# A change to a kernel

A Trainium2 kernel in raw Bass. Each change is traced through the code before it is run; then its result is given, and at the end why.

## The inputs

From the reference program:

~~~python
kernel_name = 'mk_recurrent_d1_jaxref_r8_9edaf7'
_drawn_inputs = setup_inputs
def setup_inputs(seed: int=0):
    np.random.seed(seed)
    _w = jnp.asarray
    def _L0_attn_setup():
        import jax, jax.numpy as jnp
        import numpy as np
        import math
        B, S, D = (1, 256, 512)
        H, KV, HD = (32, 8, 128)
        GROUPS = H // KV
        SYS_LEN, IMG_LEN = (35, 72)
        ENH, SUP = (1.5, 0.5)
        ROPE_BASE = 10000.0
        def _rope_cos_sin(seq_len, dtype):
            inv_freq = 1.0 / ROPE_BASE ** (jnp.arange(0, HD, 2, dtype=jnp.float32) / HD)
            pos = jnp.arange(seq_len, dtype=jnp.float32)
            freqs = pos[:, None] * inv_freq[None, :]
            emb = jnp.concatenate([freqs, freqs], axis=-1)
            return (jnp.cos(emb).astype(dtype), jnp.sin(emb).astype(dtype))
        def _rotate_half(x):
            x1, x2 = (x[..., :HD // 2], x[..., HD // 2:])
            return jnp.concatenate([-x2, x1], axis=-1)
        key = jax.random.key(seed)
        ks = jax.random.split(key, 5)
        scale = 0.02
        return {'hidden_states': jax.random.normal(ks[0], (B, S, D), dtype=jnp.float32), 'wq': jax.random.normal(ks[1], (H * HD, D), dtype=jnp.float32) * scale, 'wk': jax.random.normal(ks[2], (KV * HD, D), dtype=jnp.float32) * scale, 'wv': jax.random.normal(ks[3], (KV * HD, D), dtype=jnp.float32) * scale, 'wo': jax.random.normal(ks[4], (D, H * HD), dtype=jnp.float32) * scale}
    _L0_attn_in = _L0_attn_setup()
    def _L0_ffn_setup():
        import jax, jax.numpy as jnp
        import numpy as np
        LORA_SCALE = 16.0 / jnp.sqrt(16.0)
        TOP_K = 2
        key = jax.random.key(seed)
        k1, k2, k3, k4 = jax.random.split(key, 4)
        B_, S, D, O, E, R = (4, 256, 512, 512, 4, 16)
        x = jax.random.normal(k1, (B_, S, D), dtype=jnp.float32)
        router_w = jax.random.normal(k2, (E, D), dtype=jnp.float32) * 0.02
        A = jax.random.normal(k3, (E, R, D), dtype=jnp.float32) * 0.02
        B = jax.random.normal(k4, (O,), dtype=jnp.float32)
        B = jax.random.normal(k4, (E, O, R), dtype=jnp.float32) * 0.02
        return {'x': x, 'router_w': router_w, 'A': A, 'B': B}
    _L0_ffn_in = _L0_ffn_setup()
    _d = {'L0_attn_hidden_states': _L0_attn_in['hidden_states'], 'L0_attn_wq': _L0_attn_in['wq'], 'L0_attn_wk': _L0_attn_in['wk'], 'L0_attn_wv': _L0_attn_in['wv'], 'L0_attn_wo': _L0_attn_in['wo'], 'L0_ffn_router_w': _L0_ffn_in['router_w'], 'L0_ffn_A': _L0_ffn_in['A'], 'L0_ffn_B': _L0_ffn_in['B']}
    _x0 = _d['L0_attn_hidden_states']
    _d['L0_attn_hidden_states'] = jax.random.normal(jax.random.fold_in(jax.random.key(seed), 1), (8, 256, 512), dtype=_x0.dtype)
    del _x0
    return _d
def setup_inputs(seed=0):
    import zlib
    import numpy as np
    out = dict(_drawn_inputs(seed))
    spreads = {}
    factors = {'L0_attn_wq': 8.0,
     'L0_attn_wk': 8.0,
     'L0_attn_wv': 8.0,
     'L0_attn_wo': 8.0,
     'L0_ffn_router_w': 8.0,
     'L0_ffn_A': 8.0,
     'L0_ffn_B': 8.0}
    for name, (base, spread) in spreads.items():
        noise = np.random.default_rng([zlib.crc32(name.encode()), seed]).standard_normal(out[name].shape)
        drawn = base * np.exp(spread * noise) if base else spread * noise
        out[name] = jnp.asarray(drawn.astype(out[name].dtype))
    for name, factor in factors.items():
        out[name] = (out[name] * factor).astype(out[name].dtype)
    return out
~~~

## The kernel

This version passes the check below. Parts that the changes do not touch are left out, as marked.

~~~python
from contextlib import ExitStack
import numpy as np
import concourse.bass as bass
from concourse import mybir
F32 = mybir.dt.float32
F32R = mybir.dt.float32r
ALU = mybir.AluOpType
ACT = mybir.ActivationFunctionType
AX = mybir.AxisListType
P = 128
BATCHES, SEQ, DM = 8, 256, 512
HEADS, KV_HEADS, HD = 32, 8, 128
GROUP = HEADS // KV_HEADS
EXPERTS, RANK = 4, 16
# ... lines 15 to 18 left out
TOKENS = BATCHES * SEQ
TILES = TOKENS // P
BLOCK = 2 * SEQ
BLOCKS = TOKENS // BLOCK
BLOCK_TILES = BLOCK // P
# ... lines 24 to 28 left out
WK, WQ, WV, WO = 0, 1, 5, 6
CHUNKS = 10
AR = EXPERTS * RANK + EXPERTS
ER = EXPERTS * RANK
T_COSQ, T_SINQ, T_COSK, T_SINK, T_MASK, T_RATIO, T_IDENT = 0, 256, 512, 768, 1024, 1280, 1408
T_COLS = 1536
K, H0, H1, H2, H3 = range(5)
KINDS = ["k", "h0", "h1", "h2", "h3"]
BUF = {K: 0, H0: 1, H1: 1, H2: 0, H3: 1}
V = 5
WRITTEN = 8
FINAL = UNITS - BLOCKS
LAST = UNITS - 1
# ... lines 42 to 44 left out
def build(nc, x, w_seq, a_r, b_t, tables, out):
# ... lines 46 to 49 left out
    with ctx:
        def sb(name, shape, dt=F32, scope=ctx):
            return scope.enter_context(nc.sbuf_tensor(name, shape, dt))
        def pb(name, shape):
            return ctx.enter_context(nc.psum_tensor(name, shape, F32))
        def sem(name):
            return ctx.enter_context(nc.semaphore(name))
# ... lines 57 to 59 left out
        x_sb = sb("x_sb", [P, TILES, DM], F32, x_scope)
# ... lines 61 to 76 left out
        b_raw = sb("b_raw", [P, DM])
# ... lines 78 to 82 left out
        w_hi = sb("w_hi", [P, CHUNKS, 512], F32R)
# ... lines 84 to 88 left out
        v_hi = sb("v_hi", [P, BLOCK_TILES, HD], F32R)
        v_lo = sb("v_lo", [P, BLOCK_TILES, HD], F32R)
# ... lines 91 to 94 left out
        v_T = sb("v_T", [P, BLOCK])
        tab = sb("tab", [P, T_COLS])
        raw = sb("raw", [P, 2, 512])
        row_min = sb("row_min", [P, 2, 4])
        row_sum = sb("row_sum", [P, 4])
        row_inv = sb("row_inv", [P, 4])
        zero = sb("zero", [P, 1])
# ... lines 102 to 107 stand in the diff
        pT_hi = sb("pT_hi", [P, 2, ROWS], F32R)
        pT_lo = sb("pT_lo", [P, 2, ROWS], F32R)
        ident = tab[:, T_IDENT:T_IDENT + P]
        bank_a = pb("bank_a", [P, 512])
        bank_b = pb("bank_b", [P, 512])
        pair = [pb("pair0", [P, 2, 512]), pb("pair1", [P, 2, 512])]
        pv_ps = pb("pv_ps", [P, 512])
# ... lines 115 to 124 stand in the diff
        land_in = [sem(f"land_in{c}") for c in range(len(landing))]
        ar_in = sem("ar_in")
        b_in = sem("b_in")
        bhi_done = sem("bhi_done")
        blo_done = sem("blo_done")
        gmhi_done = sem("gmhi_done")
        stat_done = sem("stat_done")
        aggr_done = sem("aggr_done")
# ... lines 133 to 138 stand in the diff
        xlo_done = sem("xlo_done")
        arhi_done = sem("arhi_done")
        ar_done = sem("ar_done")
        gate_step = sem("gate_step")
# ... lines 143 to 150 left out
        whi_done = sem("whi_done")
        zero_done = sem("zero_done")
        w_ready = [sem(f"w_ready{c}") for c in range(CHUNKS)]
# ... lines 154 to 161 left out
        vT_done = sem("vT_done")
        vhi_done = sem("vhi_done")
        v_ready = sem("v_ready")
# ... lines 165 to 178 left out
        o_done = sem("o_done")
# ... lines 180 to 184 left out
        X_FIRST = 2 * BLOCK_TILES
# ... lines 186 to 196 left out
        for what, _ in steps[len(places):]:
# ... lines 198 to 210 left out
        def wait_side(eng, uses):
            if uses > SIDE_X:
                eng.wait_ge(side_out, uses - SIDE_X)
            elif uses:
                eng.wait_ge(xlo_done, X_FIRST + uses)
# ... lines 216 to 218 left out
        block = ctx.enter_context(nc.Block())
        def is_unit(u, n):
            return isinstance(u, int) and u == n
        def value(eng, v):
            return v if isinstance(v, int) else eng.snap(v)
        def slots(eng, u):
            return {c: value(eng, 4 * u + c) for c in range(-3, 8)}
        def units(eng, u):
            return [value(eng, u + c) if c else u for c in range(4)]
        @block.sync
# ... lines 229 to 240 stand in the diff
            def load_chunk(g, c):
                before = (c - 2) % CHUNKS
                sp.wait_ge(w_ready[before], value(sp, g + 1 if c >= 2 else g))
                sp.dma_start(raw[:, c % 2, :], w_seq[value(sp, g * CHUNKS + c), :, :]).then_inc(raw_in[c % 2], 16)
# ... lines 245 to 253 left out
            for r in range(2):
                sp.wait_ge(gate_out[r], 16 * TILES // 2)
            def load_xg(t, s):
                for dst, src in zip(xg[s], (x_t, g_dram)):
                    sp.dma_start(dst, src[t, :, :]).then_inc(xg_in[s], 16)
# ... lines 259 to 277 left out
            sp.wait_ge(out_done, 16 * TILES)
        @block.gpsimd
        def _(pool):
# ... lines 281 to 284 left out
            def inverse_std(b, t=None):
                s = slice(BLOCK_TILES * b, BLOCK_TILES * (b + 1)) if t is None else slice(t, t + 1)
                n = BLOCK_TILES if t is None else 1
                pool.wait_ge(vareps_done, BLOCK_TILES + b if t is None else t + 1)
                nc.gpsimd.tensor_tensor(rstd[:, s], meanvar[:, s, 1], minus_half[:, 0:n], ALU.pow).then_inc(rstd_done, 1)
            def split(g, c):
                r = c % 2
                pool.wait_ge(raw_in[r], value(pool, 16 * (CHUNKS // 2 * g + c // 2 - 2)))
                nc.gpsimd.tensor_tensor(w_hi[:, c, :], raw[:, r, :], zero[:, 0:1].to_broadcast([P, 512]),
                                        ALU.add).then_inc(whi_done, 1)
                pool.wait_ge(whi_done, value(pool, CHUNKS * g + c + 1))
# ... lines 296 to 307 stand in the diff
            def add_residual(t, s):
# ... lines 309 to 347 stand in the diff
                    if c2 is not None:
                        sin_product(H1, c2)
                        sin_product(H2, c2)
                    if g_next is None and i > 0:
# ... lines 352 to 355 left out
                    if i == 2 and g_next is not None:
                        pool.wait_ge(proj_done[H2], old)
                        split(g_next, WQ + 2)
                        pool.wait_ge(proj_done[H3], old)
# ... lines 360 to 362 left out
                    if i == 1 and g_next is not None:
                        pool.wait_ge(proj_done[K], old)
                        split(g_next, WK)
                        pool.wait_ge(proj_done[H0], old)
                        split(g_next, WQ)
                    if c3 is not None:
                        sin_product(K, c3)
                        sin_product(H0, c3)
                    if i == 2 and g_next is not None:
                        pool.wait_ge(proj_done[V], old)
                        split(g_next, WV)
                    if g_next is None:
# ... lines 375 to 380 stand in the diff
            add_residual(TILES - 3, 1)
        def three_pass(dst, w, x0):
            for c in range(DC):
                for n, (a, xs) in enumerate(((0, xT_hi), (0, xT_lo), (1, xT_hi))):
                    mm = nc.tensor.matmul(dst, w(a, c), xs[:, c, bass.ds(x0, BLOCK)], start=(c == 0 and n == 0),
                                          stop=(c == DC - 1 and n == 2))
            return mm
        def turn_x(t, bank):
            nc.tensor.wait_ge(norm_done, t + 1)
            for c in range(DC):
                mm = nc.tensor.transpose(bank[:, c * P:(c + 1) * P], x_sb[:, t, c * P:(c + 1) * P], ident)
            mm.then_inc(xpose_done, 1)
        def pe_side(u, j, p):
# ... lines 394 to 400 left out
            tiles = max(0, 4 * u - 1)
# ... lines 402 to 404 left out
            t0 = BLOCK_TILES * i
# ... lines 406 to 409 left out
            elif what == "ar":
# ... lines 411 to 413 left out
                three_pass(o_ps[0:AR, :], lambda w, c: (ar_hi, ar_lo)[w][:, c, :], BLOCK * i).then_inc(side_ps, 1)
            elif what == "mt":
                for t in range(BLOCK_TILES):
                    mm = nc.tensor.transpose(o_ps[:, AR * t:AR * (t + 1)], mid_T[:, t * P:(t + 1) * P],
                                             ident[0:AR, 0:AR])
                mm.then_inc(side_ps, 1)
            elif what == "gt":
# ... lines 421 to 423 left out
                for t in range(BLOCK_TILES):
                    mm = nc.tensor.transpose(o_ps[0:ER, t * P:(t + 1) * P], mid[:, t0 + t, 0:ER], ident)
                mm.then_inc(side_ps, 1)
            else:
                t = i % BLOCK_TILES
                nc.tensor.matmul(o_ps[:, :], gm_T[:, t * P:(t + 1) * P], b_hi[:, :], start=True, stop=False)
                nc.tensor.matmul(o_ps[:, :], gm_T[0:ER, t * P:(t + 1) * P], b_lo, start=False, stop=True)\
                    .then_inc(side_ps, 1)
        def project(kind, bank, chunk, x0, weights):
# ... lines 433 to 441 stand in the diff
            k0, k1 = slice(SEQ * b, SEQ * b + P), slice(SEQ * b, SEQ * b + SEQ)
            late = slice(SEQ * b + P, SEQ * b + SEQ)
            for h in range(2):
                head = 2 * hp + h
# ... lines 446 to 448 left out
                for n, (a, k) in enumerate(((q_hi, k_hi), (q_hi, k_lo), (q_lo, k_hi))):
                    mm = nc.tensor.matmul(ps[:, h, 2 * P:], a[:, head, late], k[:, k1], start=(n == 0), stop=(n == 2))
            mm.then_inc(scores_done, 1)
        def turn_probs(j):
            ps = pair[j % 2]
            for h in range(2):
                for s in range(ROWS // P):
                    mm = nc.tensor.transpose(ps[:, h, s * P:(s + 1) * P], probs[:, j % 2, h, s * P:(s + 1) * P], ident)
            mm.then_inc(pT_ps, 1)
        def prob_value(j):
# ... lines 459 to 462 left out
            for i, (dst, v, kb, p, c) in enumerate(parts):
                mm = nc.tensor.matmul(dst, v[:, 2 * b + kb, :], p[:, :, c:c + (P if kb else SEQ)], start=(i == 0), stop=(i == 5))
            mm.then_inc(pv_done, 1)
        def output_heads(b, t, bank, heads):
            rows = slice(SEQ * b + P * t, SEQ * b + P * (t + 1))
            for h in heads:
                for i, (a, w) in enumerate(((attn_hi, w_hi), (attn_hi, w_lo), (attn_lo, w_hi))):
                    mm = nc.tensor.matmul(bank, a[:, h, rows], w[:, WO + h, :], start=(h == 0 and i == 0),
                                          stop=(h == GROUP - 1 and i == 2))
            return mm
        def bank_free(kind, count):
            nc.tensor.wait_ge(cos_done[kind], count)
# ... lines 475 to 479 left out
        def output_tile(b, t, attn, before, weights=None, uses=0):
# ... lines 481 to 489 left out
        def pe_unit(u):
            pe = nc.tensor
            first, last, ahead = is_unit(u, 0), is_unit(u, LAST), not (is_unit(u, LAST) or is_unit(u, LAST - 1))
# ... lines 493 to 564 left out
            if not last:
                if ahead:
                    bank_free(K, c3)
                else:
                    pe.wait_ge(vT_done, c2)
                turn_v()
            if not last:
                bank_free(*((H0, c3) if ahead else (H3, c2)))
# ... lines 573 to 615 stand in the diff
            pe_unit(LAST - 1)
            pe_unit(LAST)
            n = 4 * UNITS
            for t in range(2):
                output_heads(1, t, pair[0][:, t, :], range(0, 2))
            pe.wait_ge(attn_ready, n)
            for t in range(2):
                output_heads(1, t, pair[0][:, t, :], range(2, GROUP)).then_inc(o_done, 1)
        def x_high(t, bank):
            nc.scalar.wait_ge(xpose_done, t + 1)
            nc.scalar.activation(xT_hi[:, :, t * P:(t + 1) * P], bank.rearrange("p (c t) -> p c t", c=DC),
                                 ACT.Copy).then_inc(xhi_done, 1)
# ... lines 628 to 630 left out
        def act_side(u, j, p):
# ... lines 632 to 660 left out
        def swap_halves(kind, bank, count, before, before_count):
            act = nc.scalar
            act.wait_ge(proj_done[kind], count)
            if before is not None:
                act.wait_ge(sum_done[before], before_count)
            r = rot[:, BUF[kind], :]
            half = HD // 2
            nc.scalar.activation(r[0:half, :], bank[half:HD, :], ACT.Copy)
            nc.scalar.activation(r[half:HD, :], bank[0:half, :], ACT.Copy).then_inc(rot_done[kind], 1)
        def q_high(kind, count, used):
            act = nc.scalar
            act.wait_ge(sum_done[kind], count)
            if used is not None:
                act.wait_ge(scores_done, used)
            nc.scalar.activation(q_hi[:, kind - H0, :], cosx[:, BUF[kind], :], ACT.Copy).then_inc(qhi_done[kind], 1)
        def k_high(count, used):
            act = nc.scalar
            act.wait_ge(sum_done[K], count)
# ... lines 679 to 696 stand in the diff
            nc.scalar.activation(probs[:, j % 2, :, 0:P], pair[j % 2][:, :, P:2 * P], ACT.Copy).then_inc(hilo_done, 1)
        def exponents(j, done):
            act = nc.scalar
            act.wait_ge(masked_done, done)
            for h in range(2):
                for qt in range(2):
                    s = probs[:, j % 2, h, P * qt:P * qt + P * (qt + 1)]
                    i = 2 * h + qt
                    a = nc.scalar.activation(s, s, ACT.Exp, bias=row_min[:, j % 2, i:i + 1], scale=-1.0,
                                             accum_out=row_sum[:, i:i + 1])
            a.then_inc(exp_done, 1)
        def normalise_rows(j, done):
            act = nc.scalar
            act.wait_ge(inv_done, done)
            for h in range(2):
                for qt in range(2):
                    s = probs[:, j % 2, h, P * qt:P * qt + P * (qt + 1)]
                    i = 2 * h + qt
                    a = nc.scalar.activation(s, s, ACT.Copy, scale=row_inv[:, i:i + 1])
            a.then_inc(probs_ready, 1)
        def rows_high(j, done, before):
            act = nc.scalar
            act.wait_ge(pT_ps, done)
            if before is not None:
                act.wait_ge(pv_done, before)
            nc.scalar.activation(pT_hi[:, :, :], pair[j % 2][:, :, 0:ROWS], ACT.Copy).then_inc(pThi_done, 1)
        def attn_high(j, done, old):
            act = nc.scalar
            act.wait_ge(pv_done, done)
            if old is not None:
                act.wait_ge(o_done, old)
            nc.scalar.activation(attn_hi[:, 2 * (j % 2):2 * (j % 2) + 2, SEQ * (j // 2):SEQ * (j // 2 + 1)],
                                 pv_ps[:, :].rearrange("p (h q) -> p h q", h=2), ACT.Copy).then_inc(attnhi_done, 1)
        def act_unit(u):
            first, last, ahead = is_unit(u, 0), is_unit(u, LAST), not (is_unit(u, LAST) or is_unit(u, LAST - 1))
# ... lines 732 to 779 left out
            if not last:
                exponents(0, n4[5])
                low_scores(1, n4[6])
                normalise_rows(0, n4[5])
            attn_high(3, n4[4], None if first else n4[0])
# ... lines 785 to 825 stand in the diff
            low_scores(1, 2)
# ... lines 827 to 833 stand in the diff
            act_unit(LAST)
        def statistics(tiles, count):
            dve = nc.vector
            for t in tiles:
                ins = nc.vector.bn_stats(stats[:, t % BLOCK_TILES, :], x_sb[:, t, :])
            ins.then_inc(stat_done, 1)
            dve.wait_ge(stat_done, count)
            for t in tiles:
                ins = nc.vector.bn_aggr(meanvar[:, t, :], stats[:, t % BLOCK_TILES, :])
            ins.then_inc(aggr_done, 1)
# ... lines 844 to 859 stand in the diff
            nc.vector.tensor_tensor(xT_lo[:, :, s], bank.rearrange("p (c t) -> p c t", c=DC),
                                    xT_hi[:, :, s].bitcast(F32), ALU.subtract).then_inc(xlo_done, 1)
        def split_ar():
            dve = nc.vector
# ... lines 864 to 872 left out
        def dve_side(u, j, p):
# ... lines 874 to 902 left out
        def route_choose():
# ... lines 904 to 925 left out
            tt(gate[:, :, :], logits, wide(gmax[:, :]), ALU.subtract).then_inc(gate_shift, 1)
        def route_weigh():
# ... lines 928 to 934 left out
            for e in range(EXPERTS):
                m = mid[:, :, RANK * e:RANK * (e + 1)]
                ins = tt(m, m, gate[:, :, e].unsqueeze(2).to_broadcast([P, TILES, RANK]), ALU.mult)
            ins.then_inc(gm_done, 1)
        def cos_product(kind, bank, count, old=None, old_count=None):
# ... lines 940 to 945 stand in the diff
                                    tab[:, s:s + SEQ].unsqueeze(1).to_broadcast([P, 2, SEQ]),
                                    ALU.mult).then_inc(cos_done[kind], 1)
        def rotate(kind, count):
            nc.vector.wait_ge(sin_done[kind], count)
            nc.vector.wait_ge(cos_done[kind], count)
            dst = k_full[:, :] if kind == K else cosx[:, BUF[kind], :]
            nc.vector.tensor_tensor(dst, cosx[:, BUF[kind], :], rot[:, BUF[kind], :], ALU.add)\
                .then_inc(sum_done[kind], 1)
        def q_low(kind, count):
            nc.vector.wait_ge(qhi_done[kind], count)
            h = kind - H0
            nc.vector.tensor_tensor(q_lo[:, h, :], cosx[:, BUF[kind], :], q_hi[:, h, :].bitcast(F32), ALU.subtract)\
                .then_inc(q_ready[kind], 1)
# ... lines 959 to 967 stand in the diff
            s = (slice(None), slice(2 * (j % 2), 2 * (j % 2) + 2), slice(SEQ * (j // 2), SEQ * (j // 2 + 1)))
            nc.vector.tensor_tensor(attn_lo[s], pv_ps[:, :].rearrange("p (h q) -> p h q", h=2),
                                    attn_hi[s].bitcast(F32), ALU.subtract).then_inc(attn_ready, 1)
        def rows_low(j, done):
            nc.vector.wait_ge(pThi_done, done)
            nc.vector.tensor_tensor(pT_lo[:, :, :], pair[j % 2][:, :, 0:ROWS], pT_hi[:, :, :].bitcast(F32),
                                    ALU.subtract).then_inc(pT_ready, 1)
        def mask_rows(j, done):
# ... lines 976 to 995 left out
        def row_inverse(done):
            nc.vector.wait_ge(exp_done, done)
            nc.vector.reciprocal(row_inv[:, :], row_sum[:, :]).then_inc(inv_done, 1)
        def add_tile(tile, done, start=False, final=None, bank=None, xg_set=None, tail=False):
# ... lines 1000 to 1009 left out
            dve.wait_ge(xg_in[xg_set], value(dve, 32 * (final // 2 + 1)) if xg_set < 2 else 32)
            nc.vector.tensor_tensor(y, y, xg[xg_set][1], ALU.mult).then_inc(y_gated, 1)
# ... lines 1012 to 1015 left out
        def dve_unit(u):
            first, last, ahead = is_unit(u, 0), is_unit(u, LAST), not (is_unit(u, LAST) or is_unit(u, LAST - 1))
# ... lines 1018 to 1020 left out
            def tile_in(b, t):
                k = 2 * b + t
                back = 4 if b else 0
                final = 4 * (u - FINAL) + k - back if closing and not (u == FINAL and b) else None
                add_tile(value(nc.vector, (4 * u + k - back + TILES) % TILES), value(nc.vector, 4 * u + k + 1 - back),
                         start=isinstance(u, int) and u - b < BLOCKS, final=final, bank=(o_ps, bank_b)[t][:, :], xg_set=t)
# ... lines 1027 to 1041 stand in the diff
            row_inverse(n4[3])
            if not last:
# ... lines 1044 to 1051 stand in the diff
                cos_product(H2, bank_b, c2)
            dve_side(u, 1, 2)
            if not last:
                q_low(H1, c2)
# ... lines 1056 to 1089 left out
            attn_low(3, n4[4])
            tile_in(0, 1)
            if ahead:
                rotate(H0, c3)
# ... lines 1094 to 1142 stand in the diff
                dve_unit(u)
            n = 4 * UNITS
            for i in range(2):
                t = TILES - 2 + i
                add_tile(t, n - 1 + i, final=t, bank=pair[0][:, i, :], xg_set=2 * i, tail=True)
def kernel(**inputs):
# ... lines 1149 to 1154 left out
    w_seq = np.ascontiguousarray(np.concatenate(
# ... lines 1156 to 1160 left out
    b_t = np.ascontiguousarray(np.asarray(inputs["L0_ffn_B"]).transpose(0, 2, 1).reshape(EXPERTS * RANK, DM))
# ... lines 1162 to 1171 left out
    tables = np.concatenate([cos, sin, cos * fold, sin * fold, mask, ratio, np.eye(P)], axis=1).astype(f32)
# ... lines 1173 to 1180 left out
~~~

## The check

Each version is built for the chip and then run in the instruction-level simulator with its race detector on. The run must end, and the outputs must be finite and agree with the reference within bounds. A version can fail by a data race, a semaphore race, a deadlock, NaN or inf, wrong values, a read of memory that it has not written, or a refusal by the build. The simulator fills memory that was never written with NaN and refuses most reads of bytes that still belong to an earlier tile. The race detector takes semaphore waits and drains, with what follows from them, as order. Queue order serves between TensorE's matmuls and transposes, except in the row-tile case below; on another engine it does not order a compute instruction's write after an earlier compute instruction's read, whatever the distance. It also counts as data races, when nothing orders them, two engines on one PSUM bank and 32-partition quadrant, reads included; two matmuls from different row tiles of one tiling mode into one bank and quadrant; and two Pool instructions in which different Q7 cores both read or both write the same 16 partitions, the cores being counted from each operand's start partition. A wait on an engine's compute instruction covers its earlier compute instructions. Most reads of SBUF or PSUM bytes last written under another tensor's name are refused, padding included.

## Change 1, to the kernel above

~~~diff
--- before.py
+++ after.py
@@ -102,6 +102,7 @@
         stats = sb("stats", [P, BLOCK_TILES, 6])
         meanvar = sb("meanvar", [P, TILES, 2])
         rstd = sb("rstd", [P, TILES])
+        shift = sb("shift", [P, TILES])
         minus_half = sb("minus_half", [P, BLOCK_TILES])
         attn_hi = sb("attn_hi", [P, GROUP, BLOCK], F32R)
         attn_lo = sb("attn_lo", [P, GROUP, BLOCK], F32R)
@@ -115,10 +116,13 @@
         o_ps = pb("o_ps", [P, 512])
         probs_flat = probs[:, :, :, :].rearrange("p i h k -> p (i h k)")
         landing = [raw[:, 0, :], raw[:, 1, :], v_T[:, :]] + [probs_flat[:, 512 * i:512 * (i + 1)] for i in range(3)]
-        first_banks = [pair[0][:, 0, :], pair[0][:, 1, :], pair[1][:, 0, :], pair[1][:, 1, :],
-                       pair[1][:, 0, :], pair[1][:, 1, :], pv_ps[:, :], o_ps[:, :]]
+        first_banks = [pair[0][:, 0, :], pair[0][:, 1, :], pair[1][:, 0, :], pair[1][:, 1, :]] + \
+                      [pair[0][:, 0, :], pair[0][:, 1, :]] * 2
+        FIRST_V, FIRST_H3 = pair[1][:, 0, :], pair[1][:, 1, :]
+        FIRST = (WK, WQ, WQ + 1, WQ + 2, WV, WQ + 3)
         mid_flat = mid[:, :, :].rearrange("p t r -> p (t r)")
         xg = [(mid_flat[:, 0:DM], mid_flat[:, DM:2 * DM]), (raw[:, 0, :], raw[:, 1, :]), (rot[:, 0, :], cosx[:, 0, :])]
+        ident_in = sem("ident_in")
         tables_in = sem("tables_in")
         x_in = [sem(f"x_in{b}") for b in range(BLOCKS)]
         x0_in = [sem(f"x0_in{t}") for t in range(BLOCK_TILES)]
@@ -133,6 +137,7 @@
         vareps_done = sem("vareps_done")
         half_done = sem("half_done")
         rstd_done = sem("rstd_done")
+        shift_done = sem("shift_done")
         norm_done = sem("norm_done")
         xpose_done = sem("xpose_done")
         xhi_done = sem("xhi_done")
@@ -229,12 +234,17 @@
         def _(sp):
             for t in range(BLOCK_TILES):
                 sp.dma_start(x_sb[:, t, :], x_t[t, :, :]).then_inc(x0_in[t], 16)
-            for c in range(len(landing)):
+            for c in range(WQ + 1):
+                sp.dma_start(landing[c], w_seq[c, :, :]).then_inc(land_in[c], 16)
+            sp.dma_start(tab[:, 0:T_IDENT], tables[:, 0:T_IDENT]).then_inc(tables_in, 16)
+            for c in range(WQ + 1, len(landing)):
                 sp.dma_start(landing[c], w_seq[c, :, :]).then_inc(land_in[c], 16)
             for b in range(1, BLOCKS):
                 sp.dma_start(x_sb[:, BLOCK_TILES * b:BLOCK_TILES * (b + 1), :],
                              x_t[BLOCK_TILES * b:BLOCK_TILES * (b + 1), :, :].rearrange("t p d -> p t d"))\
                   .then_inc(x_in[b], 16)
+            for half in range(2):
+                sp.dma_start(b_raw[ER * half:ER * (half + 1), :], b_t).then_inc(b_in, 16)
             for c in range(WO, WO + 2):
                 sp.wait_ge(w_ready[c - WO], 1)
                 sp.dma_start(raw[:, c % 2, :], w_seq[c, :, :]).then_inc(raw_in[c % 2], 16)
@@ -296,12 +306,14 @@
                 nc.gpsimd.tensor_tensor(w_lo[:, c, :], raw[:, r, :], w_hi[:, c, :].bitcast(F32),
                                         ALU.subtract).then_inc(w_ready[c], 1)
             def first_low(c):
-                pool.wait_ge(whi_done, c + 1)
+                pool.wait_ge(whi_done, FIRST.index(c) + 1)
                 nc.gpsimd.tensor_tensor(w_lo[:, c, :], landing[c], w_hi[:, c, :].bitcast(F32), ALU.subtract)\
                     .then_inc(w_ready[c], 1)
             def sin_product(kind, count):
                 s = T_SINK if kind == K else T_SINQ
                 v = rot[:, BUF[kind], :].rearrange("p (b t) -> p b t", b=2)
+                if is_unit(count, 1):
+                    pool.wait_ge(tables_in, 16)
                 pool.wait_ge(rot_done[kind], count)
                 nc.gpsimd.tensor_tensor(v, v, tab[:, s:s + SEQ].unsqueeze(1).to_broadcast([P, 2, SEQ]),
                                         ALU.mult).then_inc(sin_done[kind], 1)
@@ -309,39 +321,19 @@
                 y = y_sum[:, t, :]
                 pool.wait_ge(y_gated, t + 1)
                 nc.gpsimd.tensor_tensor(y, y, xg[s][0], ALU.add).then_inc(y_final, 1)
-            for t in range(BLOCK_TILES):
-                inverse_std(0, t)
-            for c in range(WQ + 2):
-                first_low(c)
-            inverse_std(1)
-            first_low(WQ + 2)
-            pool.wait_ge(tables_in, 16)
-            sin_product(K, 1)
-            first_low(WV)
-            sin_product(H0, 1)
-            first_low(WQ + 3)
-            sin_product(H1, 1)
-            sin_product(H2, 1)
-            sin_product(H3, 1)
-            sin_product(H0, 2)
-            inverse_std(2)
-            sin_product(K, 2)
             def group(g, g_next):
-                first = is_unit(g, 0)
+                first = 1 if is_unit(g, 0) else 0
                 u0 = value(pool, 4 * g)
                 old = None if g_next is None else value(pool, u0 + 4)
-                for i in range(BLOCKS):
+                for i in range(first, BLOCKS):
                     c2 = None if g_next is None and i == 3 else value(pool, u0 + i + 2)
                     c3 = None if g_next is None and i >= 2 else value(pool, u0 + i + 3)
                     if g_next is None and i > 0:
                         add_residual(4 * i - 2, 0)
                     if i == 0:
-                        if not first:
-                            pool.wait_ge(o_done, value(pool, 4 * u0))
+                        pool.wait_ge(o_done, value(pool, 4 * u0))
                         split(g, WO)
                         split(g, WO + 1)
-                        if first:
-                            inverse_std(3)
                     if i == 2 and g_next is not None:
                         pool.wait_ge(proj_done[H1], old)
                         split(g_next, WQ + 1)
@@ -375,6 +367,37 @@
                         add_residual(4 * i, 0)
                         if i < 3:
                             add_residual(4 * i + 1, 1)
+            def pool_opening():
+                inverse_std(0, 0)
+                inverse_std(0, 1)
+                inverse_std(0, 2)
+                first_low(WK)
+                inverse_std(0, 3)
+                first_low(WQ)
+                first_low(WQ + 1)
+                inverse_std(1)
+                sin_product(K, 1)
+                first_low(WQ + 2)
+                sin_product(H0, 1)
+                first_low(WV)
+                inverse_std(2)
+                first_low(WQ + 3)
+                sin_product(H1, 1)
+                sin_product(H2, 1)
+                sin_product(H3, 1)
+                sin_product(H0, 2)
+                sin_product(K, 2)
+                inverse_std(3)
+                split(0, WO)
+                split(0, WO + 1)
+                sin_product(H1, 2)
+                sin_product(H2, 2)
+                split(0, WO + 2)
+                split(0, WO + 3)
+                sin_product(H3, 2)
+                sin_product(K, 3)
+                sin_product(H0, 3)
+            pool_opening()
             group(0, 1)
             loop(pool, 1, KV_HEADS - 1, lambda g: group(g, pool.snap(g + 1)))
             group(KV_HEADS - 1, None)
@@ -433,9 +456,9 @@
             nc.tensor.wait_ge(w_ready[chunk], weights)
             three_pass(bank[:, :], lambda w, c: (w_hi, w_lo)[w][:, chunk, c * P:(c + 1) * P], x0)\
                 .then_inc(proj_done[kind], 1)
-        def turn_v():
+        def turn_v(bank=bank_a):
             for t in range(BLOCK_TILES):
-                mm = nc.tensor.transpose(bank_a[:, t * P:(t + 1) * P], v_T[:, t * P:(t + 1) * P], ident)
+                mm = nc.tensor.transpose(bank[:, t * P:(t + 1) * P], v_T[:, t * P:(t + 1) * P], ident)
             mm.then_inc(vt_ps, 1)
         def scores(j):
             b, hp, ps = j // 2, j % 2, pair[j % 2]
@@ -573,43 +596,43 @@
             output_tile(0, 1, n4[2], n4[0] if last else None)
         @block.tensor
         def _(pe):
-            pe.wait_ge(tables_in, 16)
-            def keep_clock(columns, times):
+            pe.wait_ge(ident_in, 16)
+            def keep_clock(times):
                 for _ in range(times):
-                    nc.tensor.matmul(o_ps[:, 0:columns], ident, tab[:, 0:columns], start=True, stop=True)
-            keep_clock(512, 2)
+                    nc.tensor.matmul(o_ps[:, 0:P], ident, ident, start=True, stop=True)
+            keep_clock(8)
             for t in range(BLOCK_TILES):
                 turn_x(t, first_banks[t])
-                keep_clock(P, 2)
-            keep_clock(512, 1)
+                keep_clock(2)
+            keep_clock(4)
             pe.wait_ge(xlo_done, BLOCK_TILES)
             project(K, bank_a, WK, 0, 1)
             project(H0, bank_b, WQ, 0, 1)
             project(H1, pv_ps, WQ + 1, 0, 1)
             project(H2, o_ps, WQ + 2, 0, 1)
-            bank_free(K, 1)
-            project(V, bank_a, WV, 0, 1)
             turn_x(4, first_banks[4])
             turn_x(5, first_banks[5])
-            bank_free(H0, 1)
-            project(H3, bank_b, WQ + 3, 0, 1)
+            project(V, FIRST_V, WV, 0, 1)
+            pe.wait_ge(xlo_done, 5)
+            turn_x(6, first_banks[6])
+            pe.wait_ge(xlo_done, 6)
+            turn_x(7, first_banks[7])
+            project(H3, FIRST_H3, WQ + 3, 0, 1)
+            pe.wait_ge(vT_done, 1)
+            bank_free(H1, 1)
+            turn_v(pv_ps)
+            pe.wait_ge(xlo_done, X_FIRST)
             for kind in (K, H0, H1):
                 pe.wait_ge(q_ready[kind], 1)
             scores(0)
-            bank_free(H1, 1)
-            turn_x(6, first_banks[6])
-            bank_free(H2, 1)
-            turn_x(7, first_banks[7])
-            pe.wait_ge(vT_done, 1)
-            turn_v()
-            pe.wait_ge(xlo_done, X_FIRST)
+            bank_free(H0, 1)
+            project(H0, bank_b, WQ, BLOCK, 1)
+            bank_free(K, 1)
+            project(K, bank_a, WK, BLOCK, 1)
             bank_free(H3, 1)
-            project(H0, bank_b, WQ, BLOCK, 1)
             for kind in (H2, H3):
                 pe.wait_ge(q_ready[kind], 1)
             scores(1)
-            pe.wait_ge(v_ready, 1)
-            project(K, bank_a, WK, BLOCK, 1)
             for u in range(WRITTEN):
                 pe_unit(u)
             loop(pe, WRITTEN, LAST - 1, pe_unit)
@@ -679,18 +702,18 @@
             if used is not None:
                 act.wait_ge(scores_done, used)
             nc.scalar.activation(k_hi, k_full[:, :], ACT.Copy).then_inc(qhi_done[K], 1)
-        def copy_vT(count, before_count):
+        def copy_vT(count, before_count, bank=bank_a):
             act = nc.scalar
             act.wait_ge(proj_done[V], count)
             if before_count is not None:
                 act.wait_ge(vt_ps, before_count)
-            nc.scalar.activation(v_T[:, :], bank_a[:, :], ACT.Copy).then_inc(vT_done, 1)
-        def v_high(count, used):
+            nc.scalar.activation(v_T[:, :], bank[:, :], ACT.Copy).then_inc(vT_done, 1)
+        def v_high(count, used, bank=bank_a):
             act = nc.scalar
             act.wait_ge(vt_ps, count)
             if used is not None:
                 act.wait_ge(pv_done, used)
-            nc.scalar.activation(v_hi[:, :, :], bank_a[:, :].rearrange("p (k d) -> p k d", k=BLOCK_TILES),
+            nc.scalar.activation(v_hi[:, :, :], bank[:, :].rearrange("p (k d) -> p k d", k=BLOCK_TILES),
                                  ACT.Copy).then_inc(vhi_done, 1)
         def low_scores(j, done):
             nc.scalar.wait_ge(scores_done, done)
@@ -785,41 +808,51 @@
             if not last:
                 v_high(c2, n4[4])
                 exponents(1, n4[6])
-        @block.scalar
-        def _(act):
-            nc.scalar.dma_start(tab[:, :], tables).then_inc(tables_in, 16)
-            for half in range(2):
-                nc.scalar.dma_start(b_raw[ER * half:ER * (half + 1), :], b_t).then_inc(b_in, 16)
-            def first_high(c):
-                nc.scalar.wait_ge(land_in[c], 16)
-                nc.scalar.activation(w_hi[:, c, :], landing[c], ACT.Copy).then_inc(whi_done, 1)
-            for t in range(BLOCK_TILES - 1):
-                x_high(t, first_banks[t])
+        def x_shifted(t0, t1, count):
+            nc.scalar.wait_ge(shift_done, count)
+            for t in range(t0, t1):
+                nc.scalar.activation(x_sb[:, t, :], x_sb[:, t, :], ACT.Identity, bias=shift[:, t:t + 1],
+                                     scale=rstd[:, t:t + 1]).then_inc(norm_done, 1)
+        def first_high(c):
+            nc.scalar.wait_ge(land_in[c], 16)
+            nc.scalar.activation(w_hi[:, c, :], landing[c], ACT.Copy).then_inc(whi_done, 1)
+        def weights_split():
+            for c in (WQ + 2, WQ + 3, WV):
+                nc.scalar.wait_ge(w_ready[c], 1)
+        def act_opening():
+            x_shifted(0, 1, 1)
+            x_shifted(1, 2, 2)
+            x_high(0, first_banks[0])
             first_high(WK)
-            x_high(BLOCK_TILES - 1, first_banks[BLOCK_TILES - 1])
-            for c in range(WQ, WQ + 3):
-                first_high(c)
+            x_shifted(2, 3, 3)
+            x_high(1, first_banks[1])
+            x_shifted(3, 4, 4)
+            x_high(2, first_banks[2])
+            first_high(WQ)
+            x_high(3, first_banks[3])
+            first_high(WQ + 1)
+            first_high(WQ + 2)
             swap_halves(K, bank_a, 1, None, None)
             first_high(WV)
+            x_shifted(4, 8, 5)
             swap_halves(H0, bank_b, 1, None, None)
             first_high(WQ + 3)
             k_high(1, None)
             swap_halves(H1, pv_ps, 1, H0, 1)
             q_high(H0, 1, None)
+            x_shifted(8, 12, 6)
+            x_high(4, first_banks[4])
+            x_high(5, first_banks[5])
+            copy_vT(1, None, FIRST_V)
             swap_halves(H2, o_ps, 1, K, 1)
             q_high(H1, 1, None)
-            copy_vT(1, None)
-            x_high(4, first_banks[4])
-            x_high(5, first_banks[5])
-            swap_halves(H3, bank_b, 1, H1, 1)
-            act.wait_ge(w_ready[WQ + 2], 1)
-            act.wait_ge(w_ready[WQ + 3], 1)
-            act.wait_ge(w_ready[WV], 1)
+            x_high(6, first_banks[6])
+            x_high(7, first_banks[7])
+            swap_halves(H3, FIRST_H3, 1, H1, 1)
+            weights_split()
             low_scores(0, 1)
             q_high(H2, 1, None)
-            x_high(6, first_banks[6])
-            x_high(7, first_banks[7])
-            v_high(1, None)
+            v_high(1, None, pv_ps)
             q_high(H3, 1, None)
             exponents(0, 1)
             swap_halves(H0, bank_b, 2, H3, 1)
@@ -827,7 +860,50 @@
             normalise_rows(0, 1)
             swap_halves(K, bank_a, 2, H2, 1)
             exponents(1, 2)
-            for u in range(WRITTEN):
+            x_shifted(12, 16, 7)
+            rows_high(0, 1, None)
+            normalise_rows(1, 2)
+            low_scores(2, 3)
+            q_high(H0, 2, 3)
+            rows_high(1, 2, 1)
+            attn_high(0, 1, None)
+            exponents(2, 3)
+            act_side(0, 1, 0)
+            swap_halves(H1, bank_a, 2, H0, 2)
+            low_scores(3, 4)
+            act_side(0, 1, 1)
+            k_high(2, 4)
+            normalise_rows(2, 3)
+            attn_high(1, 2, None)
+            swap_halves(H2, bank_b, 2, K, 2)
+            act_side(0, 1, 2)
+            q_high(H1, 2, 3)
+            act_side(0, 1, 3)
+            rows_high(2, 3, 2)
+            exponents(3, 4)
+            act_side(0, 2, 0)
+            swap_halves(H3, bank_b, 2, H1, 2)
+            copy_vT(2, 1)
+            low_scores(0, 5)
+            act_side(0, 2, 1)
+            normalise_rows(3, 4)
+            q_high(H2, 2, 4)
+            attn_high(2, 3, None)
+            swap_halves(K, bank_a, 3, H2, 2)
+            q_high(H3, 2, 4)
+            swap_halves(H0, bank_b, 3, H3, 2)
+            rows_high(3, 4, 3)
+            exponents(0, 5)
+            low_scores(1, 6)
+            normalise_rows(0, 5)
+            attn_high(3, 4, None)
+            v_high(2, 4)
+            exponents(1, 6)
+        @block.scalar
+        def _(act):
+            nc.scalar.dma_start(ident, tables[:, T_IDENT:T_COLS]).then_inc(ident_in, 16)
+            act_opening()
+            for u in range(1, WRITTEN):
                 act_unit(u)
             loop(act, WRITTEN, LAST - 1, act_unit)
             act_unit(LAST - 1)
@@ -844,16 +920,16 @@
             dve.wait_ge(aggr_done, count)
             s = slice(tiles[0], tiles[-1] + 1)
             nc.vector.tensor_scalar(meanvar[:, s, 1], meanvar[:, s, 1], EPS, None, ALU.add).then_inc(vareps_done, 1)
-        def normalise(tiles, count):
+        def shifts(t0, t1, count):
             nc.vector.wait_ge(rstd_done, count)
-            for t in tiles:
-                nc.vector.tensor_scalar(x_sb[:, t, :], x_sb[:, t, :], meanvar[:, t, 0:1], rstd[:, t:t + 1],
-                                        ALU.subtract, ALU.mult).then_inc(norm_done, 1)
+            nc.vector.scalar_tensor_tensor(out=shift[:, t0:t1], in0=meanvar[:, t0:t1, 0], scalar=-1.0,
+                                           in1=rstd[:, t0:t1], op0=ALU.mult, op1=ALU.mult).then_inc(shift_done, 1)
+        def first_statistics(t):
+            nc.vector.wait_ge(x0_in[t], 16)
+            statistics([t], t + 1)
         def block_statistics(b):
             nc.vector.wait_ge(x_in[b], 16)
             statistics(range(BLOCK_TILES * b, BLOCK_TILES * (b + 1)), BLOCK_TILES + b)
-        def block_normalise(b):
-            normalise(range(BLOCK_TILES * b, BLOCK_TILES * (b + 1)), BLOCK_TILES + b)
         def x_low(t, bank):
             s = slice(t * P, (t + 1) * P)
             nc.vector.wait_ge(xhi_done, t + 1)
@@ -940,6 +1016,8 @@
             s = T_COSK if kind == K else T_COSQ
             if old is not None:
                 nc.vector.wait_ge(q_ready[old], old_count)
+            if is_unit(count, 1):
+                nc.vector.wait_ge(tables_in, 16)
             nc.vector.wait_ge(rot_done[kind], count)
             nc.vector.tensor_tensor(cosx[:, BUF[kind], :].rearrange("p (b t) -> p b t", b=2),
                                     bank[:, :].rearrange("p (b t) -> p b t", b=2),
@@ -959,9 +1037,9 @@
         def k_low(count):
             nc.vector.wait_ge(qhi_done[K], count)
             nc.vector.tensor_tensor(k_lo, k_full[:, :], k_hi.bitcast(F32), ALU.subtract).then_inc(q_ready[K], 1)
-        def v_low(count):
+        def v_low(count, bank=bank_a):
             nc.vector.wait_ge(vhi_done, count)
-            nc.vector.tensor_tensor(v_lo[:, :, :], bank_a[:, :].rearrange("p (k d) -> p k d", k=BLOCK_TILES),
+            nc.vector.tensor_tensor(v_lo[:, :, :], bank[:, :].rearrange("p (k d) -> p k d", k=BLOCK_TILES),
                                     v_hi[:, :, :].bitcast(F32), ALU.subtract).then_inc(v_ready, 1)
         def attn_low(j, done):
             nc.vector.wait_ge(attnhi_done, done)
@@ -1027,15 +1105,11 @@
             rows_low(0, n4[1])
             if not first:
                 tile_in(1, 0)
-            if first:
-                block_statistics(3)
             mask_rows(2, n4[3])
             if not last:
                 q_low(H0, c2)
             if not first:
                 tile_in(1, 1)
-            if first:
-                block_normalise(2)
             rows_low(1, n4[2])
             attn_low(0, n4[1])
             dve_side(u, 1, 0)
@@ -1044,8 +1118,6 @@
                 cos_product(H1, bank_a, c2, H0, c2)
             mask_rows(3, n4[4])
             dve_side(u, 1, 1)
-            if first:
-                block_normalise(3)
             if not last:
                 rotate(H1, c2)
                 k_low(c2)
@@ -1094,49 +1166,97 @@
             if not last:
                 v_low(c2)
                 row_inverse(n4[6])
-        @block.vector
-        def _(dve):
-            for t in range(BLOCK_TILES):
-                dve.wait_ge(x0_in[t], 16)
-                statistics([t], t + 1)
-                if t > 0:
-                    normalise([t - 1], t)
-            normalise([BLOCK_TILES - 1], BLOCK_TILES)
-            for t in range(BLOCK_TILES):
-                x_low(t, first_banks[t])
+        def dve_opening():
+            first_statistics(0)
+            first_statistics(1)
+            shifts(0, 1, 1)
+            first_statistics(2)
+            shifts(1, 2, 2)
+            x_low(0, first_banks[0])
+            first_statistics(3)
+            shifts(2, 3, 3)
+            x_low(1, first_banks[1])
+            shifts(3, 4, 4)
+            x_low(2, first_banks[2])
+            x_low(3, first_banks[3])
             block_statistics(1)
-            dve.wait_ge(tables_in, 16)
+            shifts(4, 8, 5)
             cos_product(K, bank_a, 1)
-            block_normalise(1)
-            cos_product(H0, bank_b, 1)
             rotate(K, 1)
             k_low(1)
+            cos_product(H0, bank_b, 1)
             rotate(H0, 1)
+            block_statistics(2)
             q_low(H0, 1)
             cos_product(H1, pv_ps, 1, H0, 1)
+            shifts(8, 12, 6)
+            x_low(4, first_banks[4])
+            x_low(5, first_banks[5])
             cos_product(H2, o_ps, 1)
             rotate(H1, 1)
             q_low(H1, 1)
             rotate(H2, 1)
-            x_low(4, first_banks[4])
-            x_low(5, first_banks[5])
-            cos_product(H3, bank_b, 1, H1, 1)
+            x_low(6, first_banks[6])
+            x_low(7, first_banks[7])
+            cos_product(H3, FIRST_H3, 1, H1, 1)
             mask_rows(0, 1)
             q_low(H2, 1)
-            x_low(6, first_banks[6])
-            x_low(7, first_banks[7])
             rotate(H3, 1)
-            v_low(1)
+            v_low(1, pv_ps)
             q_low(H3, 1)
             row_inverse(1)
             cos_product(H0, bank_b, 2, H3, 1)
             mask_rows(1, 2)
             rotate(H0, 2)
-            block_statistics(2)
             cos_product(K, bank_a, 2, H2, 1)
             rotate(K, 2)
             row_inverse(2)
-            for u in range(WRITTEN):
+            block_statistics(3)
+            shifts(12, 16, 7)
+            rows_low(0, 1)
+            mask_rows(2, 3)
+            q_low(H0, 2)
+            rows_low(1, 2)
+            attn_low(0, 1)
+            dve_side(0, 1, 0)
+            row_inverse(3)
+            cos_product(H1, bank_a, 2, H0, 2)
+            mask_rows(3, 4)
+            dve_side(0, 1, 1)
+            rotate(H1, 2)
+            k_low(2)
+            cos_product(H2, bank_b, 2)
+            dve_side(0, 1, 2)
+            q_low(H1, 2)
+            dve_side(0, 1, 3)
+            rows_low(2, 3)
+            attn_low(1, 2)
+            rotate(H2, 2)
+            row_inverse(4)
+            dve_side(0, 2, 0)
+            cos_product(H3, bank_b, 2, H1, 2)
+            mask_rows(0, 5)
+            dve_side(0, 2, 1)
+            rotate(H3, 2)
+            q_low(H2, 2)
+            q_low(H3, 2)
+            cos_product(K, bank_a, 3, H2, 2)
+            rows_low(3, 4)
+            attn_low(2, 3)
+            add_tile(0, 1, start=True, bank=o_ps[:, :])
+            cos_product(H0, bank_b, 3, H3, 2)
+            row_inverse(5)
+            mask_rows(1, 6)
+            rotate(K, 3)
+            attn_low(3, 4)
+            add_tile(1, 2, start=True, bank=bank_b[:, :])
+            rotate(H0, 3)
+            v_low(2)
+            row_inverse(6)
+        @block.vector
+        def _(dve):
+            dve_opening()
+            for u in range(1, WRITTEN):
                 dve_unit(u)
             loop(dve, WRITTEN, FINAL, dve_unit)
             for u in range(FINAL, UNITS):
~~~

### Trace

1. Hunks in order.
 - `shift` [P, TILES] is added.
 - `first_banks` now gives tiles 4 to 7 pair0[0], pair0[1], pair0[0], pair0[1]. `FIRST_V` is pair1[0], `FIRST_H3` is pair1[1], and `FIRST` and `ident_in` are added.
 - `shift_done` is added.
 - SP: tab columns 0:1408 and `b_raw` load here.
 - Pool: `first_low` counts through `FIRST`; `sin_product` waits for tables at count 1; unit 0 is written out in `pool_opening`, and `group` starts at i=1 for g=0.
 - PE: `turn_v` takes a bank, and the opening is reordered.
 - ACT: `copy_vT` and `v_high` take a bank, `x_shifted` normalises, and unit 0 is written out.
 - DVE: `shifts` replaces normalise, cos waits for tables, `v_low` takes a bank, and unit 0 is written out.

2. Is `shift` legal and correct? The STT computes (mean * -1.0) * rstd over matching [P, n] operands in SBUF from partition 0. ACT computes rstd*x + shift, which equals (x-mean)*rstd. The Trainium skill's ScalarE page gives `func(scale * in + bias)` with [128,1] pointer operands. The mean is read after `dve.wait_ge(aggr_done, count)` and rstd after the `rstd_done` wait. Growth is 64 bytes a partition.

3. Counts of `rstd_done`: tiles 0 to 3 give 1 to 4, block 1 gives 5, block 2 gives 6, block 3 gives 7. The calls `shifts(0,1,1)` to `shifts(12,16,7)` match, and `x_shifted` waits for shift 1 to 7. Increments of `norm_done` now all come from ACT in tile order, so `turn_x(t)` at t+1 still names its tile. ACT's overwrite of x_sb follows DVE's bn_stats reads, since `shift_done` comes later on DVE.

4. Does the `whi_done` order match? ACT's `first_high` sequence is WK, WQ, WQ+1, WQ+2, WV, WQ+3 = 0,1,2,3,5,4, equal to `FIRST`. `first_low(WV)` waits for 5 and `first_low(WQ+3)` for 6. `split(0, WO)` then increments to 7 and waits for 10*0+6+1 = 7. Pool had already seen 6, so no mixed increment can satisfy it early.

5. Tables: PE reads only `ident`, covered by `ident_in` 16. Columns 0:1408 are first read by cos K 1 and sin K 1, each behind `tables_in` 16. Mask reads come later on DVE. The two DMAs write disjoint columns. `b_in` still gets two increments of 16.

6. Landings: raw[0] and raw[1] are overwritten only after w_ready[0] and w_ready[1]. v_T holds WQ+1; `copy_vT(1)` waits for proj V, and PE waited for w_ready[WQ+1] before H1, so both readers are done. The probs landings hold chunks 3, 4, 5; `weights_split` waits for all three before `low_scores(0, 1)`.

7. PSUM opening. After `xlo_done` 4 all four first banks are free. turn_x(4) and (5) take pair0[0] and pair0[1], and V takes pair1[0]. turn_x(6) waits for xlo 5, which means x_high(4) and x_low(4) are finished with pair0[0]; turn_x(7) waits for xlo 6. H3 goes into pair1[1]. `scores(0)` rewrites pair0 after xlo 8. `scores(1)` rewrites pair1 after `vT_done` 1 (pair1[0]) and `bank_free(H3, 1)` (pair1[1]); cos itself waited for rot, so ACT's read is covered.

8. pv_ps: `turn_v(pv_ps)` comes after `bank_free(H1, 1)`. ACT reads at vt_ps 1, DVE at vhi. The wait `pe.wait_ge(v_ready, 1)` is removed: can prob_value(0) overwrite pv_ps or read v_lo too soon? Its own wait lines are left out. The probabilities it reads come from `rows_low(0, 1)`, which DVE issues after `v_low(1, pv_ps)`, so a wait on `pT_ready` covers v_low. bank_a no longer holds V, so the second K project needs only `bank_free(K, 1)`, which is present.

9. Rot and cosx reuse. Swaps wait for: H1 on sum H0, H2 on K, H3 on H1, H0(2) on H3, K(2) on H2, H1(2) on H0(2), H2(2) on K(2), H3(2) on H1(2), K(3) on H2(2), H0(3) on H3(2). Each names the last user of that buffer. Cos waits on q_ready are H1 on H0, H3 on H1, H0(2) on H3, K(2) on H2, and so on. Cos H2 needs rot H2, which followed sum K. rotate(K,2) overwrites k_full after k_low(1): rot K 2 comes from ACT after it saw sum H0 1, and rotate H0 follows k_low on DVE.

10. Deadlock, start. ACT shifts 0 and 1, then x_high(0) needs PE turn_x(0), which needs norm 1. first_high(WK) lets Pool reach inverse_std(0,3), whose vareps 4 needs DVE `first_statistics(3)`, behind x_low(0), behind x_high(0). That is met. shift 3 has rstd 3 before first_low(WK). x_low(1) needs x_high(1), which needs x_shifted(2), fed by shifts(2,3,3), issued before x_low(1). No cycle.

11. Deadlock, middle. x_shifted(4,8,5) needs rstd 5; Pool gets there after first_low(WQ+1), whose whi 3 precedes swap K on ACT. k_low(1) needs k_high, behind swap H0, which needs only PE. Pool inverse_std(2) needs block_statistics(2), behind rotate(H0,1), whose sin H0 Pool issued before. x_shifted(8,12,6) needs cos H1 on DVE, whose swap and q_high(H0) precede it on ACT. x_high(4) needs norm 5 and the H2 project, whose w_ready is earlier on Pool. x_high(6) needs xlo 5, before cos H2 on DVE. low_scores(0) needs q_ready H1, which follows q_high(H1), earlier on ACT.

12. Deadlock, late. exponents(0,1) needs mask_rows(0,1), ahead of rotate H3. swap K 2 precedes exponents(1,2), and cos K 2 and rotate K 2 precede row_inverse(2), so both run. x_shifted(12,16,7) needs shifts at 7 and inverse_std(3), after sin K 2; neither depends on ACT's later work. Pool's split(0,WO) needs raw_in 16, which SP sends after w_ready[0].

13. Does the written-out unit 0 match the unit body? The DVE lines printed (rows_low 0, mask 2, q_low H0, rows_low 1, attn_low 0, side, row_inverse 3, cos H1, mask 3, rotate H1, k_low, cos H2) agree. The tail agrees too, with tile_in(0,1) becoming `add_tile(1, 2, start=True, bank=bank_b)`. ACT's printed tail agrees: exponents 5, low_scores 6, normalise 5, attn_high 4, v_high, exponents 6. Side calls are (1,0) to (1,3), (2,0), (2,1) on both engines. ACT's middle and PE's unit 0 are left out, so that ordering cannot be checked fully. Counts there run consistently: scores 3, 4, 5, 6 and pv 1 to 4. Loops now start at range(1, WRITTEN), and group(0,1) starts at i=1, so nothing is doubled.

14. Tiles 12 to 15 are normalised before unit 0's main work, and tiles 8 to 11 earlier, so the side transposes of PE find `norm_done` no later in the dependency chain than before.

15. Forecast: no fault stands. The riskiest access is PE's reuse of pv_ps and v_lo without the removed v_ready wait, closed by rows_low following v_low on DVE. The remainder of risk lies in left-out middle lines of unit 0. A pass is expected.

Verdict before the run: it passes the check (chance of passing: 82 in 100).

### Result

The version passed the check.

## Why change 1 passed

A near version deadlocked:

~~~text
DeadlockException: Deadlock detected!
simulate(): machine quiescent with 62 timeline(s) still parked — deadlock:
  core 0 I-288: parked on SemWait { wait: SyncWait { sync_type: semaphore, id: 123, ant_name: Some("vareps_done"), wait_mode: sem_ge_imm, wait_value: Some(7), wait_reg: None }, receive_overhead_ns: 35 }
  core 0 I-3925: parked on SemWait { wait: SyncWait { sync_type: semaphore, id: 126, ant_name: Some("shift_done"), wait_mode: sem_ge_imm, wait_value: Some(7), wait_reg: None }, receive_overhead_ns: 8 }
[cut]
~~~

From that version to this one:

~~~diff
--- before.py
+++ after.py
@@ -386,7 +386,7 @@
                 sin_product(H2, 1)
                 sin_product(H3, 1)
-                inverse_std(3)
                 sin_product(H0, 2)
                 sin_product(K, 2)
+                inverse_std(3)
                 split(0, WO)
                 split(0, WO + 1)
~~~

The easiest place to break is Pool's in-order queue in `pool_opening`. `inverse_std(3)` waits for `vareps_done` at BLOCK_TILES + 3 = 7. Only DVE's `block_statistics(3)` brings it there, and in `dve_opening` that call stands behind `rotate(H0, 2)` and `rotate(K, 2)`. Each rotate waits for `sin_done[kind]` at 2, which Pool gives in `sin_product(H0, 2)` and `sin_product(K, 2)`.

Here both products precede `inverse_std(3)`, so DVE reaches the statistics and the wait for 7 can end. They need only rot H0 2 and rot K 2, which ACT issues before `x_shifted(12, 16, 7)`.

In the near version `inverse_std(3)` stood before both products. Pool parked on `vareps_done` 7, as I-288 shows. DVE is then likely parked in `rotate(H0, 2)` on the sin product that Pool had not issued; its entry is not among the printed ones. ACT parked on `shift_done` 7 (I-3925), the wait of `x_shifted(12, 16, 7)`, because `shifts(12, 16, 7)` follows `block_statistics(3)`. That is a downstream victim. The rule comes from the code's waits with in-order queues; the message shows the Pool and ACT waits of it, and DVE's link is read from the code. The near version on a chip: not run.

The trace in hindsight. Step 12 decided it, though thinly. It places `inverse_std(3)` "after sin K 2" and "rotate K 2" ahead of `row_inverse(2)`, but never says that `vareps_done` 7 comes from `block_statistics(3)` behind those rotates, which is the link the near version broke.

Step 13 is false in "Loops now start at range(1, WRITTEN)": that holds for ACT and DVE, while PE keeps `for u in range(WRITTEN)`.

Step 8 assumed a `pT_ready` wait in `prob_value`, and step 13 left open the order against the unprinted ACT middle and PE unit 0. The pass settles both for the simulator only.

To carry over. When an opening is written out by hand across in-order engines, take each moved wait, find the instruction that brings its semaphore to that value, and check that nothing queued ahead of that instruction needs work queued behind the wait.
